# A change to a kernel

A Trainium2 kernel in raw Bass. Each change is traced through the code before it is run; then its result is given, and at the end why.

## The inputs

From the reference program:

~~~python
kernel_name = 'mk_seq_preln_d2_jaxref_r8_1499e8'
~~~

The reference program's inputs, by name, type and shape:

~~~text
L0_attn_hidden_states: float32 [4, 1024, 128]
L0_attn_wq: float32 [128, 128]
L0_attn_bq: float32 [128]
L0_attn_wk: float32 [128, 128]
L0_attn_bk: float32 [128]
L0_attn_wv: float32 [128, 128]
L0_attn_bv: float32 [128]
L0_attn_wo: float32 [128, 128]
L0_attn_bo: float32 [128]
L0_attn_wfq: float32 [128, 128]
L0_attn_bfq: float32 [128]
L0_attn_wfg: float32 [128, 128]
L0_attn_bfg: float32 [128]
L0_attn_up: float32 [16, 1, 8]
L0_attn_uz: float32 [16, 1, 8]
L0_ffn_gate_w: float32 [64, 128]
L0_ffn_gate_b: float32 [64]
L0_ffn_w1: float32 [64, 88, 128]
L0_ffn_w2: float32 [64, 128, 88]
L0_ffn_w3: float32 [64, 88, 128]
L0_ffn_ws1: float32 [176, 128]
L0_ffn_ws2: float32 [128, 176]
L0_ffn_ws3: float32 [176, 128]
L1_attn_ln1_g: float32 [128]
L1_attn_ln1_b: float32 [128]
L1_attn_wq: float32 [128, 128]
L1_attn_wk: float32 [128, 128]
L1_attn_wv: float32 [128, 128]
L1_attn_wo: float32 [128, 128]
L1_attn_bo: float32 [128]
L1_attn_ln2_g: float32 [128]
L1_attn_ln2_b: float32 [128]
L1_attn_w_ff1: float32 [128, 512]
L1_attn_b_ff1: float32 [512]
L1_attn_w_ff2: float32 [512, 128]
L1_attn_b_ff2: float32 [128]
L1_attn_w_d: float32 [128, 128]
L1_attn_b_d: float32 [128]
L1_ffn_router_w: float32 [8, 128]
L1_ffn_gate_w: float32 [8, 128, 256]
L1_ffn_gate_b: float32 [8, 256]
L1_ffn_up_w: float32 [8, 128, 256]
L1_ffn_up_b: float32 [8, 256]
L1_ffn_down_w: float32 [8, 256, 128]
L1_ffn_down_b: float32 [8, 128]
~~~

## The kernel

This version passes the check below. Parts that the changes do not touch are left out, as marked.

~~~python
from contextlib import ExitStack
import concourse.bass as bass
from concourse import mybir
F32 = mybir.dt.float32
F32R = mybir.dt.float32r
BF16 = mybir.dt.bfloat16
I32 = mybir.dt.int32
U32 = mybir.dt.uint32
ALU = mybir.AluOpType
ACT = mybir.ActivationFunctionType
X_AXIS = mybir.AxisListType.X
P = 128
D = 128
B, S = 4, 1024
NT = B * S // P
TB = S // P
H0, DH0 = 16, 8
GH = 4
NG = H0 // GH
R = 32
EPS = 1e-5
START = 1
def stand_alone(eng):
    eng.nop(nofuse=True)
class Steps:
    def __init__(self, eng, sem, base=0, alone=False):
        self.eng, self.sem, self.base, self.alone, self.n = eng, sem, base, alone, 0
    def done(self, ins):
        ins.then_inc(self.sem, 1)
        self.n += 1
    def settle(self):
        self.eng.wait_ge(self.sem, self.base + self.n)
        if self.alone:
            stand_alone(self.eng)
    def do(self, ins):
        self.done(ins)
        self.settle()
def project_batches(nc, t, sem, ps):
    ctx = ExitStack()
    with ctx:
        def sb(name, shape, dt=F32):
            return ctx.enter_context(nc.sbuf_tensor(name, shape, dt))
# ... lines 43 to 62 left out
        X, qkv, gco = t["X"], t["qkv"], t["gco"]
        first_rows, more_rows = sem("p1_first_rows"), sem("p1_more_rows")
        loaded, st_own, own, rst, trd, turned, xts, act, pe = (sem("p1_" + n) for n in (
            "loaded", "stat_steps", "dve_steps", "rstd_ready", "xn_ready", "xn_turned", "xn_copied",
# ... lines 67 to 71 left out
        def _(sp):
            def rows(b, counter):
                sp.dma_start(X[:, b * TB:(b + 1) * TB, :],
                             t["x"][b].rearrange("(t p) d -> p t d", p=P)).then_inc(counter, 16)
            rows(0, first_rows)
            for i, n in enumerate(("wq", "wk", "wv")):
# ... lines 78 to 82 left out
            for i, n in enumerate(("bq", "bk", "bv")):
                sp.dma_start(biases[:, i * D:(i + 1) * D],
                             t[n].partition_broadcast(P)).then_inc(loaded, 16)
            for i, n in enumerate(("bq", "bfq", "bfg", "up", "uz")):
                v = t[n] if n[0] == "b" else t[n].rearrange("h a d -> (h a d)")
                sp.dma_start(cols[:, i:i + 1], v.rearrange("(p a) -> p a", a=1)).then_inc(loaded, 16)
            for b in range(1, B):
# ... lines 90 to 94 left out
        def batches(eng, body):
            body(0, True, False)
            with eng.Fori(1, B - 1) as b:
                body(b, False, False)
            body(B - 1, False, True)
        @block.gpsimd
        def _(pool):
            pool.memset(half[:], -0.5).then_inc(halfs, 1)
            pool.wait_ge(halfs, 1)
            with pool.Fori(0, B) as b:
# ... lines 105 to 114 left out
            pool.wait_ge(halfs, 1 + len(t["cleared"]) + NG + GH)
            pool.wait_ge(evac, TB)
            pool.wait_ge(own, 3 + DVE_STEPS)
            build_rows(pool, t, slice(0, TB), 0, Steps(pool, t["rows_steps"]))
        @block.vector
        def _(dve):
            def statistics(b):
                s = Steps(dve, st_own, b * STAT_STEPS, alone=True)
                for i in range(TB):
                    s.done(dve.bn_stats(stats[:, i, :], X[:, b * TB + i, :]))
                s.settle()
# ... lines 126 to 128 left out
                s.do(dve.tensor_scalar(rstd[:], mv[:, :, 1], EPS, None, ALU.add))
                assert s.n == STAT_STEPS
            def normalise(b):
                dve.wait_ge(rst, b + 1)
                for i in range(TB):
                    last = dve.tensor_scalar(xn[:, i, :], X[:, b * TB + i, :], mv[:, i, 0:1],
                                             rstd[:, i:i + 1], ALU.subtract, ALU.mult)
                last.then_inc(trd, 1)
            def body(b, first, last):
                s = Steps(dve, own, 3 + b * DVE_STEPS, alone=True)
                dve.wait_ge(act, b * ACT_STEPS + 2)
                s.do(dve.reduce_sum(glo[:, 0:1], qT[:], X_AXIS))
# ... lines 141 to 144 left out
                s.do(dve.tensor_tensor(cbias[:, 1:2], ps[6][:, 0:1], cbias[:, 0:1], ALU.add))
                for i in range(TB):
                    dve.wait_ge(tok, b * TB + i + 1)
                    dve.tensor_tensor(qkv[:, b * TB + i, :], ps[4 + i % 2][:, 0:3 * D], biases[:],
                                      ALU.add).then_inc(evac, 1)
# ... lines 150 to 152 left out
                s.do(dve.tensor_scalar(g1[:], ez[:], 1.0, None, ALU.add))
                s.do(dve.reciprocal(g2[:], g1[:, :, 0, :]))
                s.do(dve.tensor_scalar(g2[:], g2[:], float(S), -float(S // 2), ALU.mult, ALU.add))
# ... lines 156 to 160 left out
                assert s.n == DVE_STEPS, s.n
# ... lines 162 to 164 left out
            s0 = Steps(dve, own)
            for i in range(2):
                s0.done(dve.tensor_scalar(upz[:, i, :], hmask[:], cols[:, 3 + i:4 + i], None, ALU.mult))
            s0.do(dve.tensor_tensor(cbias[:, 0:1], cols[:, 1:2], cols[:, 2:3], ALU.add))
            normalise(0)
            dve.wait_ge(more_rows, 16 * (B - 1))
            batches(dve, body)
        @block.scalar
        def _(a):
            a.wait_ge(loaded, N_LOADED)
            def turned_rows(b):
                a.wait_ge(turned, b + 1)
                a.activation(xT[:], t["tp"][:], ACT.Copy).then_inc(xts, 1)
            def body(b, first, last):
                s = Steps(a, act, b * ACT_STEPS)
# ... lines 180 to 192 left out
                assert s.n == ACT_STEPS
# ... lines 194 to 196 left out
            batches(a, body)
        @block.tensor
        def _(e):
# ... lines 200 to 234 left out
            batches(e, body)
POOL_STEPS = 14
def build_rows(pool, t, tiles, g, s):
# ... lines 238 to 240 left out
    part = lambda w: qkv[:, tiles, w * D + g * R:w * D + (g + 1) * R].rearrange("p t (h d) -> p t h d", h=GH)
# ... lines 242 to 245 left out
    s.done(pool.tensor_copy(k[:, :, :, 0:8], part(1)))
    s.done(pool.tensor_copy(q[:, :, :, 24], co(0)))
    s.done(pool.tensor_copy(q[:, :, :, 28], co(1)))
    s.done(pool.tensor_copy(v[:, :, :, 0:DH0], part(2)))
    s.settle()
    s.done(pool.tensor_copy(q[:, :, :, 0:8], tmp))
    s.done(pool.tensor_copy(k[:, :, :, 16:24], f32(k[:, :, :, 0:8])))
    s.done(pool.tensor_tensor(k[:, :, :, 8:16], part(1), f32(k[:, :, :, 0:8]), ALU.subtract))
    s.done(pool.tensor_copy(q[:, :, :, 25], f32(q[:, :, :, 24])))
    s.done(pool.tensor_tensor(q[:, :, :, 26], co(0), f32(q[:, :, :, 24]), ALU.subtract))
    s.settle()
    s.done(pool.tensor_copy(q[:, :, :, 27], f32(q[:, :, :, 26])))
    s.done(pool.tensor_tensor(q[:, :, :, 29], co(1), f32(q[:, :, :, 28]), ALU.subtract))
    s.done(pool.tensor_copy(q[:, :, :, 8:16], f32(q[:, :, :, 0:8])))
    s.done(pool.tensor_tensor(q[:, :, :, 16:24], tmp, f32(q[:, :, :, 0:8]), ALU.subtract))
    assert s.n == POOL_STEPS, s.n
def attention_buffers(t, sb, sem):
    f32 = lambda ap: ap.bitcast(F32)
    t["qrow"] = sb("qrow", [P, TB, GH, R], F32R)
    t["krow"] = sb("krow", [P, TB, GH, R], F32R)
    t["kconst_sb"] = sb("kconst", [P, TB, 8])
    t["scaled"] = sb("scaled", [P, TB, R])
    t["vaug"] = [sb(f"vaug{i}", [P, TB, GH, R]) for i in range(NG)]
    t["zeros"] = sb("zeros", [P, 512])
    t["qscale"] = sb("qscale", [P, TB])
    t["cleared"] = [(f32(t["qrow"][:]), 0.0), (t["qscale"][:], DH0 ** -0.5), (t["zeros"][:], 0.0),
                    *((v[:], 0.0) for v in t["vaug"])]
class Ring:
    BANKS = 3
# ... lines 275 to 295 stand in the diff
        n -= self.BANKS
        while n >= 0 and self.events[n][1] == "-":
            n -= self.BANKS
        return n
def attend(nc, t, sem, ps):
    ctx = ExitStack()
    with ctx:
        def sb(name, shape, dt=F32):
            return ctx.enter_context(nc.sbuf_tensor(name, shape, dt))
        STEPS = 16
        BS = NG * STEPS
# ... lines 307 to 317 stand in the diff
        ctxT = [sb(f"ctxT{i}", [P, QH]) for i in range(2)]
        rden = sb("rden", [P, 2, 4, GH])
        att = t["att"]
        qrow, krow, vaug, zeros = (t[n] for n in ("qrow", "krow", "vaug", "zeros"))
        pool_own = t["rows_steps"]
# ... lines 323 to 331 stand in the diff
            out = []
# ... lines 333 to 339 stand in the diff
            return [(at + 3.2 + 1.5 * i, "QQKK"[i], v, i % 2) for i in range(4)]
        def maxima_turned(v):
            return [(STEPS * v - LEAD + 1.2, "M", v, None)]
        def context_turned(u):
            return [(8 * u + 10.4, "C", u, None)]
        LAST_ROWS = maxima(0, range(STEPS))[-1][3]
        ALL, EARLY, LATE = range(STEPS), range(LEAD), range(LEAD, STEPS)
        FIRST = [(-40 + 0.1 * i, "QQKK"[i], 0, i % 2) for i in range(4)] + maxima(0, ALL)\
            + operands_of(1) + maxima_turned(0) + maxima(1, EARLY)
        def batch_events(first, last):
            out = [] if first else context_turned(-1)
            out += maxima(1, LATE) + maxima_turned(1)
            for g in range(2, NG + 2):
                if g < NG or not last:
                    out += operands_of(g)
            for g in range(2, NG):
                out += maxima(g, ALL) + maxima_turned(g)
            if not last:
                out += maxima(NG, ALL) + maxima_turned(NG) + maxima(NG + 1, EARLY)
            for u in range(2 * NG - 1):
                out += context_turned(u)
            if last:
                out += [(BS + 1, "C", 2 * NG - 1, None)]
            elif not first:
# ... lines 364 to 367 left out
        def ring_of(b, first, last):
            if first:
                return batch0
            if last:
                r = Ring(batch_events(False, False), batch0, b)
                r.events = sorted(batch_events(False, True), key=lambda x: x[0])
                return r
            return Ring(batch_events(False, False), batch0, b)
        for r in (first_ring, batch0, ring_of(1, False, False)):
            assert all(x[1] == "X" for x in r.events[-Ring.BANKS:])
        def batches(eng, body):
            body(0, True, False)
            with eng.Fori(1, B - 1) as b:
                body(b, False, False)
            body(B - 1, False, True)
        @block.sync
        def _(sp):
            rows = t["ybuf"].rearrange("(p n) d -> p (n d)", p=P)
            W = zeros.shape[1]
            PER = ZERO_FILLS // (B * NG)
            assert rows.shape[1] == W * ZERO_FILLS
            with sp.Fori(0, B) as b:
                for u in range(NG):
                    sp.wait_ge(m_copied, b * NG + u + 1)
                    for h in range(GH):
                        sp.dma_start(
                            f32(qT[u][h * R + 30:h * R + 32, :]).rearrange("l (i q) -> l i q", i=TB),
                            f32(mT[u % 2][h * 2 * TB:(h + 1) * 2 * TB, :])).then_inc(m_in, 16)
                    for z in range(PER):
                        sp.dma_start(rows[:, bass.ds(((b * NG + u) * PER + z) * W, W)], zeros[:])\
                            .then_inc(zeroed, 16)
            sp.wait_ge(zeroed, 16 * ZERO_FILLS)
        @block.gpsimd
        def _(pool):
            def build(b, u):
                v = b * NG + u
                s = Steps(pool, pool_own, v * POOL_STEPS, alone=True)
                s.settle()
# ... lines 406 to 417 stand in the diff
                _, kind, u, at = ring.events[n]
                if kind == "-":
                    return
                bank = tp[ring.bank(n)]
                m = ring.before(n)
                if m < 0:
                    if ring.after is not None:
                        e.wait_ge(tp_free, ring.by_dve + (m + 1))
                else:
                    _, was, w, half = ring.events[m]
                    if was in "QK":
# ... lines 429 to 434 stand in the diff
                    e.wait_ge(half_copied, b * 2 * NG + u + 1)
# ... lines 436 to 442 stand in the diff
                    r = slice(h * R, (h + 1) * R)
                    last = e.matmul(bank[:], qT[u % NG][r, i * P:(i + 1) * P],
                                    kT[u % NG][r, c * 512:(c + 1) * 512], start=True, stop=True)
                elif kind == "M":
                    e.wait_ge(dve_own, (b * NG + u + 1) * M_STEPS)
                    stand_alone(e)
                    last = e.transpose(bank[0:GH * 2 * TB, 0:P],
                                       f32(mrow[:]).rearrange("p h l i -> p (h l i)"), t["ident"][:])
                else:
                    e.wait_ge(pool_own, (b * NG + u + 1) * POOL_STEPS)
                    src = {"Q": qrow, "K": krow}[kind]
                    for i in range(4):
                        last = e.transpose(bank[:, i * P:(i + 1) * P],
                                           f32(src[:, 4 * at + i, :, :]).rearrange("p h r -> p (h r)"),
# ... lines 457 to 468 left out
            def values_half(b, k, part, first):
                if first and k < 0:
                    return
                g, hf, kt = k // STEPS % NG, k // 8 % 2, k % 8
                e.wait_ge(p_ready, b * 2 * BS + 2 * k + 2)
                if kt == 0 and part == 0 and (k or not first):
                    e.wait_ge(half_copied, b * 2 * NG + k // 8)
                q = slice(part * QH // 2, (part + 1) * QH // 2)
                for h in range(GH):
                    last = e.matmul(ctxp[h * R:(h + 1) * R, q], vaug[g][:, kt, h, :],
                                    probs[:, (2 * k + h // 2) % SLOTS, h % 2, q],
                                    start=(kt == 0 and part == 0), stop=(kt == 7), skip_group_check=True)
                if part:
                    last.then_inc(pv_done, 1)
            def body(b, first, last):
                ring = ring_of(b, first, last)
                seen = [0]
                def events_to(place):
                    while seen[0] < len(ring.events) and ring.events[seen[0]][0] < place:
                        event(b, ring, seen[0])
                        seen[0] += 1
                for k in range(BS):
                    if k % STEPS == 0:
                        e.wait_ge(m_in, (b * NG + k // STEPS + 1) * 16 * GH)
# ... lines 493 to 498 left out
                    events_to(k + 1)
                    if (k - 1) % 8:
                        values_half(b, k - 1, 0, first)
                if last:
                    values_half(b, BS - 2, 1, first)
                    for part in range(2):
                        values_half(b, BS - 1, part, first)
                    events_to(BS + 2)
            for n in range(len(first_ring.events)):
                event(0, first_ring, n)
            batches(e, body)
        @block.scalar
        def _(a):
            def operands(b, ring, n):
# ... lines 513 to 519 stand in the diff
                else:
                    dst = {"Q": qT, "K": kT}[kind][u % NG]
                    a.activation(dst[:, c * 512:(c + 1) * 512], bank[:], ACT.Copy).then_inc(qk_copied, 1)
            def context(b, u):
                a.wait_ge(pv_done, b * BS + 8 * (u + 1))
# ... lines 525 to 531 stand in the diff
                    if n % 2 == 0 and (k >= 4 or not first):
                        a.wait_ge(pv_done, b * BS + k - 3)
                    a.activation(probs[:, n % SLOTS, :, :], scores[:, n % 2, :, :], ACT.Exp)\
                        .then_inc(p_ready, 1)
                    while turns and ring.events[turns[0]][0] < k + (1 if n % 2 else 0.5):
                        operands(b, ring, turns.pop(0))
                    if n % 2 == 0 and k % 8 == 1 and (k > 1 or not first):
                        context(b, k // 8 - 1)
# ... lines 540 to 546 stand in the diff
        def _(dve):
            def row_maxima(b, u, ring, n):
                dve.wait_ge(tp_free, ring.emptied(n))
# ... lines 550 to 555 stand in the diff
                assert s.n == M_STEPS
            def event(b, ring, n):
                _, kind, u, at = ring.events[n]
                bank = tp[ring.bank(n)]
                if kind == "C":
                    dve.wait_ge(tp_full, ring.full(n))
                    v = bank[:].rearrange("p (i h r) -> p i h r", i=4, h=GH)
                    dve.reciprocal(rden[:, u % 2], v[:, :, :, DH0]).then_inc(dve_c, 1)
                    dve.wait_ge(dve_c, b * 2 * NG + u + 1)
                    g, hf = u // 2 % NG, u % 2
                    tiles = bass.ds(b * TB + (4 * hf if u >= 0 else -4), 4)
                    o = att[:, tiles, g * R:(g + 1) * R].rearrange("p i (h d) -> p i h d", h=GH)
                    dve.tensor_tensor(o, v[:, :, :, 0:DH0],
                                      rden[:, u % 2].unsqueeze(3).broadcast_to([P, 4, GH, DH0]),
                                      ALU.mult).then_inc(tp_free, 1)
                elif kind == "X":
                    dve.wait_ge(tp_full, ring.full(n))
                    h, i, c = at
                    dve.reduce_max(mx[:, h, i, c:c + 1], bank[:], X_AXIS).then_inc(tp_free, 1)
                    if at == LAST_ROWS:
                        row_maxima(b, u, ring, n)
            def body(b, first, last):
                ring = ring_of(b, first, last)
                for n in range(len(ring.events)):
                    event(b, ring, n)
            for n in range(len(first_ring.events)):
                event(0, first_ring, n)
            batches(dve, body)
# ... lines 584 to 588 left out
N_TOK = B * S
def chunks(eng, body):
    body(0, 0, True, False)
    with eng.Fori(0, NC // 2 - 1) as c2:
# ... lines 593 to 595 left out
def normalise_chunk(dve, out, src, mv, c):
    for k in range(CH):
        tile = c * CH + k
        last = dve.tensor_scalar(out[:, k, :], src[:, tile, :], mv[:, 0, bass.ds(tile, 1)],
                                 mv[:, 1, bass.ds(tile, 1)], ALU.subtract, ALU.mult)
    return last
def finish_stats(dve, s, stats, mv, tmp, n):
    s.done(dve.tensor_tensor(mv[:, 0, :], stats[:, :, 1], stats[:, :, 4], ALU.add))
    s.done(dve.tensor_tensor(tmp[:, 0, :], stats[:, :, 1], stats[:, :, 4], ALU.subtract))
    s.do(dve.tensor_tensor(tmp[:, 1, :], stats[:, :, 2], stats[:, :, 5], ALU.add))
    s.done(dve.tensor_scalar(mv[:, 0, :], mv[:, 0, :], 0.5, None, ALU.mult))
    s.done(dve.tensor_scalar(tmp[:, 1, :], tmp[:, 1, :], 1.0 / D, EPS, ALU.mult, ALU.add))
    s.do(dve.scalar_tensor_tensor(out=tmp[:, 0, :], in0=tmp[:, 0, :], scalar=0.25, in1=tmp[:, 0, :],
                                  op0=ALU.mult, op1=ALU.mult))
    s.do(dve.tensor_tensor(mv[:, 1, :], tmp[:, 0, :], tmp[:, 1, :], ALU.add))
STATS_STEPS = 7
def output_projection(nc, t, sem, ps):
    ctx = ExitStack()
    with ctx:
        def sb(name, shape, dt=F32):
            return ctx.enter_context(nc.sbuf_tensor(name, shape, dt))
# ... lines 617 to 620 left out
        X, att, mv = t["X"], t["att"], t["mv"]
        loaded, biased, taken, turned, turned_sb, proj, added, own, varr = (sem("p3_" + n) for n in (
            "loaded", "x_biased", "ctx_taken", "turned", "turned_copied", "projected", "added",
            "dve_steps", "var_ready"))
# ... lines 625 to 633 left out
        def _(pool):
            pool.wait_ge(loaded, 32)
            with pool.Fori(0, NC) as c:
                pool.tensor_tensor(X[:, bass.ds(c * CH, CH), :], X[:, bass.ds(c * CH, CH), :],
                                   bo[:].unsqueeze(1).broadcast_to([P, CH, D]), ALU.add).then_inc(biased, 1)
# ... lines 639 to 642 left out
        def _(a):
            def take(c, i):
                a.activation(ctile[:, i, :, :], att[:, bass.ds(c * CH, CH), :], ACT.Copy).then_inc(taken, 1)
            def body(c, i, first, last):
                if not last:
                    a.wait_ge(turned, START + c)
                    take(c + 1, 1 - i)
                a.wait_ge(turned, START + c + 1)
                a.activation(cT[:, i, :], ps[i][:], ACT.Copy).then_inc(turned_sb, 1)
# ... lines 652 to 661 left out
            def body(c, i, first, last_chunk):
                if not last_chunk:
                    turn(c + 1, 1 - i)
                e.wait_ge(turned_sb, c + 1)
                if not first:
                    e.wait_ge(added, START + c - 1)
                for k in range(CH):
                    last = e.matmul(ps[2 + i][:, k * D:(k + 1) * D], cT[:, i, k * P:(k + 1) * P], wo[:],
                                    start=True, stop=True)
                last.then_inc(proj, 1)
# ... lines 672 to 674 left out
        def _(dve):
            def statistics(c):
                for k in range(CH):
                    dve.bn_stats(stats[:, c * CH + k, :], X[:, c * CH + k, :]).then_inc(t["stat_sem"], 1)
            def body(c, i, first, last):
                dve.wait_ge(proj, c + 1)
                dve.wait_ge(biased, c + 1)
                xc = X[:, bass.ds(c * CH, CH), :]
                dve.tensor_tensor(xc, xc, ps[2 + i][:].rearrange("p (k d) -> p k d", k=CH),
                                  ALU.add).then_inc(added, 1)
                if not first:
                    dve.wait_ge(added, START + c)
                    statistics(c - 1)
# ... lines 688 to 691 left out
            finish_stats(dve, Steps(dve, own), stats, mv, tmp, NT)
def load_weights(sp, w):
    for dst, src in w["transfers"]:
        sp.dma_start(dst, src).then_inc(w["loaded"], 16)
# ... lines 696 to 703 left out
def gate_and_shared(nc, t, sem, ps):
    ctx = ExitStack()
    with ctx:
        def sb(name, shape, dt=F32):
            return ctx.enter_context(nc.sbuf_tensor(name, shape, dt))
# ... lines 709 to 713 left out
        mx, den = sb("gmx", [P, 2, CH]), sb("gden", [P, 2, CH])
# ... lines 715 to 721 left out
        X, mv, keys = t["X"], t["mv"], t["keys"]
        (pool_own, norm, turned, turned_sb, up, sil, hrd, down, gat, ex, own, kt, stored, ysum) = (
            sem("p4_" + n) for n in ("pool_steps", "x_normed", "turned", "turned_copied", "up_done", "silu_done",
                                     "hidden_ready", "down_done", "gate_done", "exp_done", "dve_steps",
# ... lines 726 to 731 left out
        def _(sp):
            for counter in (stored, hrd, ysum, kt, t["keys_in"]):
                sp.sem_inc(counter, START)
            with sp.Fori(0, NC // 2) as c2:
# ... lines 736 to 741 left out
        def _(pool):
# ... lines 743 to 745 left out
            def body(c, i, first, last):
                s = Steps(pool, pool_own, c * POOL_CHUNK, alone=True)
                score = xrow[:, i, :, D:D + E0]
                pool.wait_ge(own, FIRST + c * DVE_STEPS + 4)
                stand_alone(pool)
                s.do(pool.tensor_tensor(score, score, bc(den[:, i, :]), ALU.mult))
                s.do(pool.tensor_tensor(sel[:], score, gb[:].unsqueeze(1).broadcast_to([P, CH, E0]),
                                        ALU.add))
                pool.wait_ge(own, FIRST + c * DVE_STEPS + 6 + 2 * CH)
                stand_alone(pool)
                if not first:
                    pool.wait_ge(kt, START + c)
                    stand_alone(pool)
                s.do(pool.tensor_tensor(keyrow[:], mask[:], bc(tokv[:, bass.ds(c * CH, CH)]), ALU.mult))
                assert s.n == POOL_CHUNK
# ... lines 761 to 766 left out
            def body(c, i, first, last):
                a.wait_ge(up, c + 1)
                a.wait_ge(hrd, START + c)
                a.activation(silu[:], t["bank23"][0:I0, :], ACT.Silu).then_inc(sil, 1)
                if not last:
                    exponentials(c + 1, 1 - i)
# ... lines 773 to 775 left out
        def _(e):
# ... lines 777 to 782 left out
            def gate(c, i, first=False):
                e.wait_ge(turned_sb, c + 1)
                if not first:
                    e.wait_ge(own, FIRST + (c - 1) * DVE_STEPS + 2)
                    stand_alone(e)
# ... lines 788 to 791 left out
            def turn_keys(c):
                e.wait_ge(pool_own, (c + 1) * POOL_CHUNK)
                e.wait_ge(t["keys_in"], START + c)
                stand_alone(e)
# ... lines 796 to 807 left out
            def body(c, i, first, last_chunk):
                e.wait_ge(turned_sb, c + 1)
                e.wait_ge(hrd, START + c)
                for w, bank in ((ws1, 2), (ws3, 4)):
                    for f in range(2):
                        last = e.matmul(ps[bank + f][0:I0, :], w[:, f * I0:(f + 1) * I0], xnT[:, i, :],
                                        start=True, stop=True)
                last.then_inc(up, 1)
                if not last_chunk:
                    turn(c + 1, 1 - i)
                if not first:
                    turn_keys(c - 1)
                    down_rows(c - 1, 1 - i)
                if not last_chunk:
                    gate(c + 1, 1 - i)
                else:
                    turn_keys(c)
                    down_rows(c, i)
# ... lines 826 to 829 left out
        def _(dve):
            Steps(dve, own).do(dve.memset(zero[:], 0.0))
            def bc(ap):
                return ap.unsqueeze(2).broadcast_to([P, CH, E0])
            def normalise(c, i):
                normalise_chunk(dve, xrow[:, i, :, 0:D], X, mv, c).then_inc(norm, 1)
# ... lines 836 to 838 left out
            def logits(c, i):
                s = Steps(dve, own, FIRST + c * DVE_STEPS, alone=True)
                dve.wait_ge(gat, c + 1)
                g = ps[1][:, 0:CH * E0].rearrange("p (k e) -> p k e", k=CH)
                s.do(dve.reduce_max(mx[:, i, :], g, X_AXIS))
                s.do(dve.tensor_tensor(sc[:], g, bc(mx[:, i, :]), ALU.subtract))
            def sums(c, i):
                s = Steps(dve, own, FIRST + c * DVE_STEPS + 2, alone=True)
                dve.wait_ge(ex, c + 1)
                s.do(dve.reduce_sum(den[:, i, :], xrow[:, i, :, D:D + E0], X_AXIS))
                s.done(dve.reciprocal(den[:, i, :], den[:, i, :]))
            def picks(c, i):
                s = Steps(dve, own, FIRST + c * DVE_STEPS + 4, alone=True)
                dve.wait_ge(pool_own, c * POOL_CHUNK + 2)
                stand_alone(dve)
                for k in range(CH):
                    s.done(dve.max(top[:, k, :], sel[:, k, :]))
                s.settle()
# ... lines 857 to 859 left out
            def masks(c, first):
                s = Steps(dve, own, FIRST + c * DVE_STEPS + 5 + 2 * CH, alone=True)
                s.settle()
                if not first:
                    dve.wait_ge(pool_own, c * POOL_CHUNK)
                    stand_alone(dve)
                s.done(dve.tensor_tensor(mask[:], rep[:], sel[:], ALU.not_equal))
            def ranks(c, i):
                s = Steps(dve, own, FIRST + c * DVE_STEPS + 6 + 2 * CH, alone=True)
                s.settle()
                for k in range(CH):
                    s.done(dve.tensor_tensor_scan(xrow[:, i, k, D + E0:ROW], mask[:, k, :], zero[:],
                                                  0.0, ALU.add, ALU.add))
                assert 6 + 2 * CH + s.n == DVE_STEPS
# ... lines 874 to 876 left out
            def finish(c):
# ... lines 878 to 881 left out
                xc = X[:, bass.ds(c * CH, CH), :]
                dve.tensor_tensor(xc, xc, ps[6][:].rearrange("p (k d) -> p k d", k=CH),
                                  ALU.add).then_inc(ysum, 1)
# ... lines 885 to 908 left out
def pick_slots(nc, t, sem, ps):
    ctx = ExitStack()
    with ctx:
        def sb(name, shape, dt=F32):
            return ctx.enter_context(nc.sbuf_tensor(name, shape, dt))
# ... lines 914 to 916 left out
        first = sb("firstk", [P, CAP])
# ... lines 918 to 924 left out
        def _(dve):
            s = Steps(dve, own)
# ... lines 927 to 941 left out
            s.do(dve.tensor_scalar(t["tok"][:], slotv[:], -1.0, float(N_TOK), ALU.mult, ALU.add))
# ... lines 943 to 949 left out
def routed_experts(nc, t, sem, ps):
    ctx = ExitStack()
    with ctx:
        def sb(name, shape, dt=F32):
            return ctx.enter_context(nc.sbuf_tensor(name, shape, dt))
# ... lines 955 to 970 left out
        (ixr, dxr, gth, turned, turned_sb, up, sil, hrd, down, own, sct, freed, yrd) = (
            sem("p6_" + n) for n in (
                "index_ready", "target_ready", "gathered", "turned", "turned_copied", "up_done",
                "silu_done", "hidden_ready", "down_done", "dve_steps", "scattered", "scatter_over",
# ... lines 975 to 978 left out
        def groups(eng, body):
            for g in range(2):
                body(g, g, g, False, 0)
            with eng.Fori(1, NGR // 2 - 1) as g2:
# ... lines 983 to 990 left out
            def body(g, i, before, last, pair):
                if before >= 2:
                    sp.wait_ge(up, START + g - 1)
                sp.dma_start(w1[:, i, :], t["w1T"][:, bass.ds(g * EG * I0, EG * I0)]).then_inc(w13[i], 16)
                sp.dma_start(w3[:, i, :], t["w3T"][:, bass.ds(g * EG * I0, EG * I0)]).then_inc(w13[i], 16)
                if before >= 2:
                    sp.wait_ge(down, START + g - 1)
                sp.dma_start(w2[:, i, :], t["w2T"][:, bass.ds(g * EG * D, EG * D)]).then_inc(wd[i], 16)
            groups(sp, body)
        @block.gpsimd
        def _(pool):
            def gather(g, i, before):
# ... lines 1003 to 1007 left out
                stand_alone(pool)
# ... lines 1009 to 1031 left out
            def body(g, i, before, last, pair):
                if not last:
                    gather(g + 1, 1 - i, before + 1)
                if before:
                    scatter(g - 1, 1 - i, before - 1)
                if last:
                    scatter(g, i, before)
# ... lines 1039 to 1062 left out
            def body(g, i, before, last_group, pair):
                e.wait_ge(turned_sb, g + 1)
                e.wait_ge(w13[i], (pair + 1) * 32)
                e.wait_ge(hrd, START + g)
                for w, bank in ((w1, 1), (w3, 2)):
                    for x in range(EG):
                        last = e.matmul(ps[bank][0:I0, x * CAP:(x + 1) * CAP],
                                        w[:, i, x * I0:(x + 1) * I0], xT[:, x * CAP:(x + 1) * CAP],
                                        start=True, stop=True)
                last.then_inc(up, 1)
                if before:
                    down_rows(g - 1, 1 - i, pair if i else pair - 1)
                if last_group:
                    down_rows(g, i, pair)
                else:
                    turn(g + 1, 1 - i)
# ... lines 1079 to 1112 left out
            def body(g, i, before, last, pair):
                dve.wait_ge(sil, g + 1)
                dve.tensor_tensor(hid[:, i, :], silu[:], ps[2][0:I0, :], ALU.mult).then_inc(hrd, 1)
                if before:
                    results(g - 1, 1 - i)
                if last:
                    results(g, i)
                else:
                    addresses(g + 1, 1 - i, before + 1)
                    turned_rows(g + 1)
# ... lines 1123 to 1155 left out
def combine(nc, t, sem, ps):
    ctx = ExitStack()
    with ctx:
        def sb(name, shape, dt=F32):
            return ctx.enter_context(nc.sbuf_tensor(name, shape, dt))
# ... lines 1161 to 1164 left out
        X, XO, mv = t["X"], t["XO"], t["mv"]
# ... lines 1166 to 1190 left out
        def _(dve):
            def statistics(src, c, done):
                for k in range(CH):
                    dve.bn_stats(stats[:, c * CH + k, :], src[:, c * CH + k, :]).then_inc(done, 1)
            def add(c, i, count, first=False):
                dve.wait_ge(ld[i], count)
# ... lines 1197 to 1205 left out
                dve.tensor_tensor(xc, xc, ysum[:, i % 2, :, :], ALU.add).then_inc(added, 1)
# ... lines 1207 to 1216 left out
            def normalise(c):
                normalise_chunk(dve, XO[:, bass.ds(c * CH, CH), :], X, mv, c).then_inc(nrm, 1)
# ... lines 1219 to 1237 left out
def linear_attention(nc, t, sem, ps):
    ctx = ExitStack()
    with ctx:
        def sb(name, shape, dt=F32):
            return ctx.enter_context(nc.sbuf_tensor(name, shape, dt))
# ... lines 1243 to 1271 left out
        def batches(eng, body):
            body(0, True, False)
            with eng.Fori(1, B - 1) as b:
                body(b, False, False)
            body(B - 1, False, True)
# ... lines 1277 to 1343 left out
            def body(b, first, last):
                project(b * CB, 0)
                turn(b * CB + 1, 1)
                if not first:
                    turn_q(b * CB - 1)
                    turn_k(b - 1)
                    context(b - 1)
                project(b * CB + 1, 1)
                if not first:
                    apply(b - 1)
                if not last:
                    turn(b * CB + 2, 0)
                turn_q(b * CB)
                if not first:
                    output(b - 1)
# ... lines 1359 to 1366 left out
        def _(a):
# ... lines 1368 to 1372 left out
            def copy_k(c):
                a.wait_ge(kmm, c + 1)
                a.activation(kT[:, bass.ds(c * W, W)], ps[1][:], ACT.Copy).then_inc(k_copied, 1)
# ... lines 1376 to 1383 left out
            def copy_q(c):
                a.wait_ge(q_turned, c + 1)
                a.activation(qT[:, bass.ds(c * W, W)], ps[4][:], ACT.Copy).then_inc(q_copied, 1)
# ... lines 1387 to 1394 left out
            def copy_applied(b):
                a.wait_ge(applied, b + 1)
                a.activation(aT[:], t["bank67"], ACT.Copy).then_inc(a_copied, 1)
            def body(b, first, last):
                if not first:
                    exp_k(b - 1)
                copy_k(b * CB)
                copy_h(b * CB + 1, 1)
                if not first:
                    copy_q(b * CB - 1)
                    copy_exp_k(b - 1)
                values_and_exp_q(b * CB)
                copy_k(b * CB + 1)
                if not first:
                    copy_applied(b - 1)
                if not last:
                    copy_h(b * CB + 2, 0)
                values_and_exp_q(b * CB + 1)
                copy_q(b * CB)
# ... lines 1414 to 1420 left out
        def _(dve):
# ... lines 1422 to 1460 left out
            def add(b):
                dve.wait_ge(projected, b + 1)
                dve.wait_ge(biased, b + 1)
                for c in range(CB):
                    xc = XO[:, bass.ds(b * TB + c * CH, CH), :]
                    dve.tensor_tensor(xc, xc, ps[6 + c][:].rearrange("p (k d) -> p k d", k=CH),
                                      ALU.add).then_inc(added, 1)
# ... lines 1468 to 1470 left out
            def body(b, first, last):
                if not first:
                    maxima_k(b - 1)
                less_maxima(b * CB)
                if not last:
                    dve.wait_ge(turned, b * CB + 1)
                    normalise(b * CB + 2, 0)
                softmax_q(b * CB, first)
                if not first:
                    context(b - 1)
                less_maxima(b * CB + 1)
                if not last:
                    dve.wait_ge(turned, b * CB + 2)
                    normalise(b * CB + 3, 1)
                softmax_q(b * CB + 1)
                if not first:
                    add(b - 1)
# ... lines 1488 to 1508 left out
def feed_forward(nc, t, sem, ps):
    ctx = ExitStack()
    with ctx:
        def sb(name, shape, dt=F32):
            return ctx.enter_context(nc.sbuf_tensor(name, shape, dt))
# ... lines 1514 to 1522 left out
        X, XO, mv = t["X"], t["XO"], t["mv"]
# ... lines 1524 to 1535 left out
        def _(pool):
# ... lines 1537 to 1541 left out
            def body(c, i, first, last):
                cs = bass.ds(c * CH, CH)
                pool.wait_ge(ysum, START + c)
                pool.tensor_tensor(yb[:, i, :, :], XO[:, cs, :],
                                   bf2[:].unsqueeze(1).broadcast_to([P, CH, D]), ALU.add).then_inc(yb_r, 1)
                pool.tensor_tensor(X[:, cs, :], X[:, cs, :],
                                   bd[:].unsqueeze(1).broadcast_to([P, CH, D]), ALU.add).then_inc(xb_r, 1)
                if not first:
                    rstd(c - 1)
                if last:
                    rstd(c)
# ... lines 1553 to 1583 left out
            def body(c, i, first, last):
                e.wait_ge(hts, c + 1)
                for n in range(NF):
                    if not first:
                        e.wait_ge(gl, START + (c - 1) * NF + n + 1)
                    e.matmul(ps[1 + n][:], wf1[:, n * P:(n + 1) * P], hT[:, i, :], start=True,
                             stop=True).then_inc(f1, 1)
                following = lambda: None if last else turn(c + 1, 1 - i)
                if first:
                    following()
                else:
                    back(c - 1, 1 - i, following)
                if last:
                    back(c, i)
# ... lines 1598 to 1600 left out
        def _(a):
# ... lines 1602 to 1606 left out
            def turned_sums(c):
                a.wait_ge(yturned, START + c + 1)
                a.activation(yT[:], ps[6][:], ACT.Copy).then_inc(yts, 1)
            def body(c, i, first, last):
                if not first:
                    a.wait_ge(f2, START + c - 1)
                for n in range(NF):
                    a.wait_ge(f1, c * NF + n + 1)
                    a.activation(f[:, i, n, :], ps[1 + n][:], ACT.Gelu_apprx_tanh,
                                 bias=bf1[:, n:n + 1]).then_inc(gl, 1)
                if not last:
                    turned_rows(c + 1, 1 - i)
                if not first:
                    turned_sums(c - 1)
                if last:
                    turned_sums(c)
# ... lines 1623 to 1625 left out
        def _(dve):
# ... lines 1627 to 1630 left out
            def back(c, i):
# ... lines 1632 to 1634 left out
                dve.tensor_tensor(y[:], ps[5][:].rearrange("p (k d) -> p k d", k=CH), yb[:, i, :, :],
                                  ALU.add).then_inc(ysum, 1)
# ... lines 1637 to 1639 left out
                dve.tensor_tensor(xc, xc, ps[7][:].rearrange("p (k d) -> p k d", k=CH),
                                  ALU.add).then_inc(xs, 1)
                dve.wait_ge(xs, START + c + 1)
                for k in range(CH):
                    dve.bn_stats(stats[:, c * CH + k, :], X[:, c * CH + k, :]).then_inc(stat, 1)
# ... lines 1645 to 1648 left out
            def body(c, i, first, last):
                if not last:
                    normalise(c + 1, 1 - i, fresh=first)
                if not first:
                    back(c - 1, 1 - i)
                if last:
                    back(c, i)
# ... lines 1656 to 1665 left out
def experts_of_two(nc, t, sem, ps):
    ctx = ExitStack()
    with ctx:
        def sb(name, shape, dt=F32):
            return ctx.enter_context(nc.sbuf_tensor(name, shape, dt))
# ... lines 1671 to 1679 left out
        prob, mx, pw = sb("prob7", [P, CH, E1]), sb("mx7", [P, CH]), sb("pw7", [P, 2, CH, E1])
# ... lines 1681 to 1684 left out
        X, mv = t["X"], t["mv"]
# ... lines 1686 to 1777 left out
        def _(a):
            a.wait_ge(ld, LOADED)
            def turned_rows(c, i):
                a.wait_ge(turned, START + c + 1)
                a.wait_ge(rt, START + c)
                a.activation(xT[:], ps[0][:], ACT.Copy).then_inc(xts, 1)
                a.activation(xh[:, i, :], ps[0][:], ACT.Copy).then_inc(xts, 1)
# ... lines 1785 to 1787 left out
            def body(c, i, first, last_chunk):
                for u in range(UN):
                    a.wait_ge(gu, c * UN + u + 1)
                    a.wait_ge(hd, START + c * UN + max(u - 1, 0))
                    a.activation(sil[:, u % 2, :], ps[2 + 2 * (u % 2)][:], ACT.Silu,
                                 bias=bg[:, u // NF, u % NF:u % NF + 1]).then_inc(sl, 1)
                    if first and u == 0:
                        exponentials(c)
                    if not last_chunk:
                        if u == (4 if first else 2):
                            turned_rows(c + 1, 1 - i)
                        elif u == 7:
                            exponentials(c + 1)
# ... lines 1801 to 1803 left out
        def _(dve):
# ... lines 1805 to 1807 left out
            def route(c, i, u, first=False):
                at = {1: 0, 4: 0, 6: 0, 9: 2, 10: 5, 11: 5 + CH, 12: 7 + CH, 13: 8 + 2 * CH}
                s = Steps(dve, own, c * DVE_STEPS + at.get(u, 0), alone=True)
                if u == 1:
                    if not first:
                        dve.wait_ge(turned, START + c)
                    normalise_chunk(dve, xf, X, mv, c).then_inc(nrm, 1)
# ... lines 1815 to 1848 left out
                elif u == 15:
# ... lines 1850 to 1852 left out
                    dve.tensor_tensor(acc[:, i, :, :], X[:, bass.ds(c * CH, CH), :],
                                      ps[0][:].rearrange("p (k d) -> p k d", k=CH),
                                      ALU.add).then_inc(ini, 1)
            def add_expert(c, i, x):
                dve.wait_ge(dn, c * E1 + x + 1)
                for k in range(CH):
# ... lines 1859 to 1862 left out
                    dve.scalar_tensor_tensor(out=acc[:, i, k, :], in0=ps[7][:, k * D:(k + 1) * D],
                                             scalar=pw[:, i, k, x:x + 1], in1=acc[:, i, k, :],
                                             op0=ALU.mult, op1=ALU.add).then_inc(ac, 1)
            def body(c, i, first, last_chunk):
                for x in range(E1):
                    for n in range(NF):
                        u = x * NF + n
                        dve.wait_ge(sl, c * UN + u + 1)
                        dve.scalar_tensor_tensor(out=hid[:, x % 2, n, :], in0=ps[3 + 2 * (u % 2)][:],
                                                 scalar=bu[:, x, n:n + 1], in1=sil[:, u % 2, :],
                                                 op0=ALU.add, op1=ALU.mult).then_inc(hd, 1)
# ... lines 1874 to 1889 left out
        def sb(name, shape, dt=F32, c=ctx):
            return c.enter_context(nc.sbuf_tensor(name, shape, dt))
        def sem(name):
            return ctx.enter_context(nc.semaphore(name))
# ... lines 1894 to 1900 left out
        t["X"] = sb("X", [P, NT, D])
# ... lines 1902 to 1941 left out
def constants(np):
# ... lines 1943 to 1946 left out
    part = np.arange(P)
# ... lines 1948 to 1990 left out
~~~

## The check

Each version is built for the chip and then run in the instruction-level simulator with its race detector on. The run must end, and the outputs must be finite and agree with the reference within bounds. A version can fail by a data race, a semaphore race, a deadlock, NaN or inf, wrong values, a read of memory that it has not written, or a refusal by the build. The simulator fills memory that was never written with NaN and refuses most reads of bytes that still belong to an earlier tile.

## Change 1, to the kernel above

~~~diff
--- before.py
+++ after.py
@@ -275,21 +275,23 @@
     def __init__(self, events, after=None, b=None):
         self.events, self.after = sorted(events, key=lambda x: x[0]), after
         if after is None:
-            self.at = self.filled = self.by_dve = 0
+            self.at = self.filled = self.by_dve = self.copied = 0
         elif b is None:
-            self.at, self.filled = after.at + len(after.events), after.filled + after.count("QKMXC")
+            self.at, self.filled = after.at + len(after.events), after.filled + after.count("QKMXYC")
             self.by_dve = after.by_dve + after.count("XC")
+            self.copied = after.copied + after.count("Y")
         else:
             assert len(self.events) % self.BANKS == 0
             self.at = after.at + len(after.events)
-            self.filled = (b - 1) * self.count("QKMXC") + (after.filled + after.count("QKMXC"))
+            self.filled = (b - 1) * self.count("QKMXYC") + (after.filled + after.count("QKMXYC"))
             self.by_dve = (b - 1) * self.count("XC") + (after.by_dve + after.count("XC"))
+            self.copied = (b - 1) * self.count("Y") + (after.copied + after.count("Y"))
     def count(self, kinds, n=None):
         return sum(x[1] in kinds for x in self.events[:n])
     def bank(self, n):
         return (self.at + n) % self.BANKS
     def full(self, n):
-        return self.filled + self.count("QKMXC", n + 1)
+        return self.filled + self.count("QKMXYC", n + 1)
     def emptied(self, n):
         return self.by_dve + self.count("XC", n + 1)
     def before(self, n):
@@ -307,11 +309,15 @@
         QH = S // 2
         LEAD = 3
         SLOTS = 8
-        M_STEPS = 3
+        M_STEPS = 4
+        YS, YG, TREE = 6, 3, 9
         ZERO_FILLS = 48
         qT = [sb(f"aqT{i}", [P, S], F32R) for i in range(NG)]
         kT = [sb(f"akT{i}", [P, S], F32R) for i in range(NG)]
         probs = sb("probs", [P, SLOTS, 2, QH])
+        ycopy, ytree = sb("ycopy", [P, 2, YG, 512]), sb("ytree", [P, YG, 256])
+        yhalf, yquarter = sb("yhalf", [P, YG, 256]), sb("yquarter", [P, YG, 128])
+        ymax = sb("ymax", [P, YS, 64])
         mx, rowmax = sb("mx", [P, GH, TB, 2]), sb("rowmax", [P, GH, TB])
         mrow = sb("mrow", [P, GH, 2, TB], F32R)
         mT = [sb(f"mT{i}", [GH * 2 * TB, P], F32R) for i in range(2)]
@@ -323,9 +329,10 @@
         scores, ctxp, tp = t["scores"], ps[4], [ps[5], ps[6], ps[7]]
         f32 = lambda ap: ap.bitcast(F32)
         (s_ready, p_ready, pv_done, half_copied, tp_full, tp_free, qk_copied, m_copied, m_in, dve_own, dve_c,
-         zeroed) = (sem("p2_" + n) for n in (
+         zeroed, y_copied, halved) = (sem("p2_" + n) for n in (
              "scores_ready", "probs_ready", "pv_done", "half_copied", "tp_full", "tp_free", "operands_copied",
-             "maxima_copied", "maxima_in", "dve_steps", "den_ready", "rows_zeroed"))
+             "maxima_copied", "maxima_in", "dve_steps", "den_ready", "rows_zeroed", "rows_copied",
+             "halved"))
         block = ctx.enter_context(nc.Block())
         def maxima(v, steps):
             lo = STEPS * (v - 1) - LEAD
@@ -333,7 +340,8 @@
             for j in range(GH * TB * 2):
                 k, r = divmod(j, 4)
                 if k in steps:
-                    out.append((lo + k + (0.1, 0.2, 0.6, 0.7)[r], "X", v, ((2, 3, 0, 1)[r], k // 2, k % 2)))
+                    kind = "Y" if r == 0 and k % 2 == 0 and k < 2 * YS else "X"
+                    out.append((lo + k + (0.1, 0.2, 0.6, 0.7)[r], kind, v, ((2, 3, 0, 1)[r], k // 2, k % 2)))
             return out
         def operands_of(v):
             at = STEPS * (v - 2)
@@ -406,12 +414,37 @@
                 pool.wait_ge(qk_copied, v * 4)
                 stand_alone(pool)
                 build_rows(pool, t, bass.ds(b * TB, TB), u, s)
-            for u in range(1, NG):
-                build(0, u)
-            with pool.Fori(1, B) as b:
+            def halve(b, u, part, fresh):
+                v = b * NG + u
+                s = Steps(pool, halved, (v * 2 + part) * TREE, alone=True)
+                s.settle()
+                pool.wait_ge(y_copied, v * YS + (part + 1) * YG)
+                stand_alone(pool)
+                src = ycopy[:, part]
+                for width, out in ((256, yhalf[:]), (128, yquarter[:]), (64, ymax[:, part * YG:(part + 1) * YG, :])):
+                    diff, low = ytree[:, :, 0:width], src[:, :, width:2 * width]
+                    s.do(pool.tensor_tensor(diff, src[:, :, 0:width], low, ALU.subtract))
+                    s.do(pool.tensor_scalar(diff, diff, 0.0, None, ALU.max))
+                    if width == 64 and not fresh:
+                        pool.wait_ge(dve_own, (v - 1) * M_STEPS + 1)
+                        stand_alone(pool)
+                    s.do(pool.tensor_tensor(out, low, diff, ALU.add))
+                    src = out
+                assert s.n == TREE
+            def body(b, first, last):
                 for u in range(NG):
-                    pool.wait_ge(pv_done, (b * NG + u - NG + 1) * STEPS)
-                    build(b, u)
+                    halve(b, u, 0, first and u == 0)
+                    if not last or u + 2 < NG:
+                        if u + 2 < NG:
+                            nb, nu = b, u + 2
+                        else:
+                            nb, nu = b + 1, u + 2 - NG
+                        if not first or nu < u:
+                            pool.wait_ge(pv_done, (nb * NG + nu - NG + 1) * STEPS)
+                        build(nb, nu)
+                    halve(b, u, 1, first and u == 0)
+            build(0, 1)
+            batches(pool, body)
         @block.tensor
         def _(e):
             def event(b, ring, n):
@@ -429,6 +462,8 @@
                         e.wait_ge(qk_copied, (b * NG + w) * 4 + (2 if was == "K" else 0) + half + 1)
                     elif was == "M":
                         e.wait_ge(m_copied, b * NG + w + 1)
+                    elif was == "Y":
+                        e.wait_ge(y_copied, ring.copied + ring.count("Y", m + 1))
                     else:
                         e.wait_ge(tp_free, ring.emptied(m))
                 if kind == "C":
@@ -436,7 +471,7 @@
                     for i in range(4):
                         last = e.transpose(bank[:, i * P:(i + 1) * P], ctxT[u % 2][:, i * P:(i + 1) * P],
                                            t["ident"][:])
-                elif kind == "X":
+                elif kind in "XY":
                     h, i, c = at
                     if (h, i, c) == (2, 0, 0):
                         e.wait_ge(qk_copied, (b * NG + u) * 4 + 4)
@@ -513,7 +548,12 @@
                 _, kind, u, c = ring.events[n]
                 bank = tp[ring.bank(n)]
                 a.wait_ge(tp_full, ring.full(n))
-                if kind == "M":
+                if kind == "Y":
+                    i = c[1]
+                    if ring.after is not None or u:
+                        a.wait_ge(halved, ((b * NG + u - 1) * 2 + i // YG) * TREE + 3)
+                    a.activation(ycopy[:, i // YG, i % YG, :], bank[:], ACT.Copy).then_inc(y_copied, 1)
+                elif kind == "M":
                     if ring.after is not None and (ring is not batch0 or u >= 2):
                         a.wait_ge(m_in, (b * NG + u - 1) * 16 * GH)
                     a.activation(mT[u % 2][:], bank[0:GH * 2 * TB, 0:P], ACT.Copy).then_inc(m_copied, 1)
@@ -525,7 +565,7 @@
                 a.activation(ctxT[u % 2][:], ctxp[:], ACT.Copy).then_inc(half_copied, 1)
             def body(b, first, last):
                 ring = ring_of(b, first, last)
-                turns = [n for n, x in enumerate(ring.events) if x[1] in "QKM"]
+                turns = [n for n, x in enumerate(ring.events) if x[1] in "QKMY"]
                 for n in range(2 * BS):
                     k = n // 2
                     a.wait_ge(s_ready, b * 2 * BS + n + 1)
@@ -540,7 +580,7 @@
                 if last:
                     context(b, 2 * NG - 1)
             for n, x in enumerate(first_ring.events):
-                if x[1] in "QKM":
+                if x[1] in "QKMY":
                     operands(0, first_ring, n)
             batches(a, body)
         @block.vector
@@ -550,6 +590,8 @@
                 if ring.after is not None:
                     dve.wait_ge(m_copied, b * NG + u)
                 s = Steps(dve, dve_own, (b * NG + u) * M_STEPS)
+                dve.wait_ge(halved, (b * NG + u + 1) * 2 * TREE)
+                s.do(dve.reduce_max(mx[:, 2, 0:YS, 0], ymax[:], X_AXIS))
                 s.do(dve.tensor_tensor(rowmax[:], mx[:, :, :, 0], mx[:, :, :, 1], ALU.max))
                 s.do(dve.tensor_copy(mrow[:, :, 0, :], rowmax[:]))
                 s.done(dve.tensor_tensor(mrow[:, :, 1, :], rowmax[:], f32(mrow[:, :, 0, :]), ALU.subtract))
~~~

### Trace

1. Hunks in order.
- `Ring` gains `copied` and counts kind "Y" in `filled`/`full`, but not in `by_dve`.
- Constants: `M_STEPS` 3 to 4, `YS, YG, TREE = 6, 3, 9`. New SBUF: `ycopy`, `ytree`, `yhalf`, `yquarter`, `ymax`.
- New semaphores `y_copied`, `halved`.
- `maxima` labels some events "Y".
- GpSimd: `halve` is added and the builds are reordered through `batches`.
- TensorE: a bank wait for `was == "Y"`, and a matmul for `kind in "XY"`.
- ScalarE: copies the Y bank into `ycopy`; `turns` includes Y.
- VectorE: `row_maxima` waits on `halved` and reduces `ymax` into `mx[:, 2, 0:YS, 0]`.

2. Which events become Y? `r == 0 and k % 2 == 0 and k < 12` gives j=4k, so k=0,2,..,10 and at=(2, k//2, 0), meaning h=2, i=0..5, c=0. The new reduce writes exactly `mx[:, 2, 0:6, 0]`; i=6,7 stay X. Each cell of `mx` has one writer per unit. Shapes: `ymax` [P,6,64] reduces to [P,6]. LAST_ROWS is j=63, (1,7,1), still an X.

3. Ring counts. The first ring has 6 Y (v=0) plus k=0,2 of EARLY for v=1, so 8. Batch 0: v=1 LATE has k=4,6,8,10, 4; v=2,3 give 12; v=4 gives 6; v=5 EARLY gives 2; total 24 = NG*6. Thus `copied` is 0, 8, then (b-1)*24+32. The last ring takes its base before its events are replaced, so that base is also correct. Scalar copies in the same sorted order, so `ring.copied + ring.count("Y", m+1)` names the copy of event m.

4. Bank reuse across rings uses `tp_free >= by_dve + (m+1)`, right only if the last three events are X or C. Does a Y fall there? The first ring ends Y -0.9, X -0.8, -0.4, -0.3. Batch 0 ends Y 63.1, X 63.2, 63.6, 63.7, and the last C is at 58.4. The assertion holds by one event. For m<0 the waits by_dve-2..by_dve name those three reductions, and an earlier Y in those banks was followed by an X that already waited.

5. Can the tensor queue stick on a Y's bank? Y at k.1 may share its bank with the event at k.7. Scalar copies Y after exp 2k, since k.1 < k+0.5. That exp needs the first scores of step k and `pv_done` of k-3. The `s_ready` producer is in left-out lines 493 to 498, so its place before the events cannot be read. What is printed shows `values_half(b, k-1, ...)` needing only exps up to 2k-1, and Q events at x.2 are served by Scalar in the same half-step. No cycle appears in the printed lines.

6. `halve` arithmetic. Width 256: diff = src[0:256]-src[256:512], max with 0, yhalf = low+diff. Width 128 reads yhalf (256 wide), width 64 reads yquarter (128 wide) and writes ymax rows part*3..+3. That is low + max(a-low, 0), equal to the maximum up to rounding. The row maximum is a softmax shift, common to numerator and denominator, so the small rounding does no harm. Three widths by three steps is 9 = TREE. All operands are F32 in SBUF, and GpSimd touches no PSUM. In-place `diff` has the same indices for input and output.

7. Is `ycopy` overwritten too soon? Scalar waits `((v-1)*2 + i//3)*9+3`. For v=1,i=0 that is 3: after the third step, the last reader of `ycopy[:, 0]`. For v=1,i=3 it is 12, third step of part 1. For v=16-1=15,i=5 it is 29*9+3=264. For v=0 nothing was there before. Every `s.do` on GpSimd settles, so the step count means completion; the Trainium skill warns that consecutive Pool instructions are no barrier between the Q7 cores, and these waits respect that.

8. `ymax` against its reader: before the width-64 add, `dve_own >= (v-1)*4+1`. The reduce is step 1 of unit v-1, so it has finished. Only v=0 skips this (`fresh`). The reduce waits `halved >= (v+1)*18`, both trees done: 18 for v=0, 288 for v=15. `M_STEPS` is four: the reduce, two more `do`, one `done`; TensorE's M wait uses the same constant.

9. New GpSimd order: build(0,1), then per u: halve part 0, build v+2, halve part 1. Targets: v=1, then 2..5 in batch 0, 6..9, 10..13, then 14,15. No gap, so the bases v*14 follow on.
`vaug` reuse: v+2=4 (u=2 of batch 0; nu=0<2) waits pv_done 16; v+2=5 waits 32. v=2,3 have unused slots. Batch 1, u=0: v+2=6 waits (6-4+1)*16=48, unit 2 finished. `qrow`/`krow` are guarded by `qk_copied >= v*4`.

10. Startup cycle? build(0,1) needs qk_copied 4, from the events at -40. Halve(0,0,0) needs 3 copies, Y at -18.9,-16.9,-14.9. build(0,2) needs qk_copied 8, copies of operands 1 ending at -8.3, which need only build(0,1). Halve(0,0,1) needs the Ys up to -8.9. VectorE blocks at the -3.3 event on halved 18, whose producers all lie earlier. Scalar's Y at -2.9 waits 3. It advances.

11. Middle trip, unit v, base 16(v-1). Part 0 Ys end at +1.1, part 1 Ys at +3.1,+5.1,+7.1. Between them build v+2 needs pv_done (v-1)*16, whose last values are of step 16(v-1)-1, and operands v+1 copied, at +7.7. VectorE needs both trees at +12.7. Part 0 of v+1 waits for VectorE's reduce of v, which needs trees already earlier in the GpSimd queue. Scalar's Y of v+1 at +13.1 needs part 0 of v. All edges point to earlier places. In the last batch u=2,3 build nothing and both trees still run.

12. `tp_full` for Y: the increment stands in left-out lines 457 to 468. `full` counts Y, and the matmul sets `last` as X does. VectorE skips Y, and `emptied` omits it. PSUM: a Y bank is read by Scalar alone after `tp_full`, and rewritten only after `y_copied` or a later reader's count.

13. Space: 12288+3072+3072+1536+1536 = 21504 bytes per partition. Known attention buffers plus X and qkv come to roughly 182 KiB, with the usable figure near 208 KiB; left-out allocations prevent an exact total. Two semaphores are added.

14. Weighing: no fault follows from the printed lines. The riskiest new access is Scalar rewriting `ycopy`, closed by the `halved` wait with `+ 3`. Remaining risk lies in hidden allocations and the order inside the tensor body. The forecast is a pass.

Verdict before the run: it passes the check (chance of passing: 84 in 100).

### Result

The version passed the check. It also gave the right result on a Trainium2 chip.

## Why change 1 passed

A near version failed with a data race:

~~~text
RaceCondition: Single-core race (core 0)
WRITE(ycopy) without proper synchronization with prior op READ(ycopy) which is Pool instruction #58, but this WRITE is only synchronized with Pool instructions through #57.
Prior Instruction I-961 :  PL TensorTensor out=[dt.float32@ytree_set:[[768, 128], [1, 768]]] in=[dt.float32@ycopy_set:[[3072, 128], [512, 3], [1, 256]], dt.float32@ycopy_set+256:[[3072, 128], [512, 3], [1, 256]]] op=AluOpType.subtract  update:S[p2_halved]++1
[cut]
~~~

From that version to this one:

~~~diff
--- before.py
+++ after.py
@@ -551,5 +551,5 @@
                 if kind == "Y":
                     i = c[1]
-                    if ring.after is not None:
+                    if ring.after is not None or u:
                         a.wait_ge(halved, ((b * NG + u - 1) * 2 + i // YG) * TREE + 3)
                     a.activation(ycopy[:, i // YG, i % YG, :], bank[:], ACT.Copy).then_inc(y_copied, 1)
~~~

The easiest place to break is `ycopy[:, 0]` before the batches start. `FIRST` ends with `maxima(1, EARLY)`. With `LEAD = 3` this adds two "Y" events of unit 1, i=0 at -2.9 and i=1 at -0.9. The first, at -2.9, overwrites a slot that GpSimd's `halve` of unit 0, part 0, may still read. Both belong to `first_ring`, whose `after` is None.

The passing guard `if ring.after is not None or u:` catches them through `u` = 1. The wait is `((0 + 1 - 1) * 2 + 0) * 9 + 3` = 3. Steps 1 and 3 of the width-256 round are the reads of `ycopy`, and `s.do` settles each one, so 3 means that both have finished. Unit 0 has no earlier reader, so skipping it is sound.

The near version tests only `ring.after is not None`, so unit 1's early copies skip the wait. Its message fits: the prior read is a subtract into `ytree` from `ycopy_set` at offsets 0 and +256. That is the first step of part 0, Pool #58, while the write is ordered only through #57. The message does not print the writer; it is likely the Scalar copy at -2.9.

The deciding rule comes from the code and the message: a rewrite needs a wait covering the other engine's last read.

The trace in hindsight. The forecast was right. Step 7 decided it, with step 10: the former fixes `+ 3` as the last reader of `ycopy[:, 0]`, the latter notes that "Scalar's Y at -2.9 waits 3", the very wait the near version lacks. Neither quotes the `or u` that makes it apply in `first_ring`; step 14 credits only the `+ 3`. Step 5 rested on left-out lines 493 to 498, step 12 on 457 to 468, and step 13 on hidden allocations. The pass settles for this build that the space suffices, that the queues advance and that the counts match; the chip run gave the right result too.

To carry over. When a new staging buffer is refilled by a prologue that runs ahead of the loop, compute the reuse wait for each prologue write by unit index, and check that the condition guarding the wait exempts only the units with no earlier reader.
